# A change to a kernel

A Trainium2 kernel in raw Bass. Each change is traced through the code before it is run; then its result is given, and at the end why.

## The inputs

From the reference program:

~~~python
kernel_name = 'mk_xattn_ffn_d4_seqx_r8_6a3fd1'
~~~

The reference program's inputs, by name, type and shape:

~~~text
x: float32 [32, 128, 128]
ctx_1024: float32 [32, 120, 128]
mask_BxSxS2_ff1: float32 [32, 128, 120]
mask_BxS2_ff1: float32 [32, 120]
mask_BxS2_ik0: int32 [32, 120]
mask_Bx1xSxS2_bk1: bool [32, 1, 128, 120]
L0_xattn_Wk: float32 [128, 128]
L0_xattn_Wv: float32 [128, 128]
L0_xattn_bv: float32 [128]
L0_xattn_Wq: float32 [128, 128]
L0_xattn_bq: float32 [128]
L0_xattn_Wo: float32 [128, 128]
L0_xattn_bo: float32 [128]
L0_ffn_w_router: float32 [128, 8]
L0_ffn_w_gating: float32 [128, 8]
L0_ffn_w_gate: float32 [8, 128, 512]
L0_ffn_w_up: float32 [8, 128, 512]
L0_ffn_w_down: float32 [8, 512, 128]
L1_xattn_W_k: float32 [128, 128]
L1_xattn_b_k: float32 [128]
L1_xattn_W_o: float32 [128, 128]
L1_xattn_b_o: float32 [128]
L1_ffn_w_gate: float32 [384, 128]
L1_ffn_w_up: float32 [384, 128]
L1_ffn_w_down: float32 [128, 384]
L2_xattn_Wq: float32 [128, 128]
L2_xattn_bq: float32 [128]
L2_xattn_Wk: float32 [128, 128]
L2_xattn_bk: float32 [128]
L2_xattn_Wv: float32 [128, 128]
L2_xattn_bv: float32 [128]
L2_xattn_Wo: float32 [128, 128]
L2_xattn_bo: float32 [128]
L2_ffn_ln1_w: float32 [128]
L2_ffn_ln1_b: float32 [128]
L2_ffn_ln2_w: float32 [128]
L2_ffn_ln2_b: float32 [128]
L2_ffn_w_qkv: float32 [128, 384]
L2_ffn_b_qkv: float32 [384]
L2_ffn_w_o: float32 [128, 128]
L2_ffn_b_o: float32 [128]
L2_ffn_w_gate: float32 [128, 8]
L2_ffn_w1: float32 [8, 128, 512]
L2_ffn_b1: float32 [8, 512]
L2_ffn_w2: float32 [8, 512, 128]
L2_ffn_b2: float32 [8, 128]
L3_xattn_wq_w: float32 [128, 128]
L3_xattn_wq_b: float32 [128]
L3_xattn_wk_w: float32 [128, 128]
L3_xattn_wk_b: float32 [128]
L3_xattn_wv_w: float32 [128, 128]
L3_xattn_wv_b: float32 [128]
L3_xattn_wo_w: float32 [128, 128]
L3_xattn_wo_b: float32 [128]
L3_ffn_w_gate: float32 [512, 128]
L3_ffn_w_up: float32 [512, 128]
L3_ffn_w_down: float32 [128, 512]
~~~

## The kernel

This version passes the check below. Parts that the changes do not touch are left out, as marked.

~~~python
import numpy as np
import concourse.bass as bass
from concourse import mybir
from contextlib import ExitStack
F32, BF16, F16 = mybir.dt.float32, mybir.dt.bfloat16, mybir.dt.float16
I32, I16, U8 = mybir.dt.int32, mybir.dt.int16, mybir.dt.uint8
ALU, ACT, AX = mybir.AluOpType, mybir.ActivationFunctionType, mybir.AxisListType
B, S, D, KEYS = 32, 128, 128, 120
QUAD = 4
TURNS = B // QUAD
TOK = QUAD * S
HEADS, DH = 16, 8
PER = 4
GROUPS = HEADS // PER
# ... lines 15 to 19 left out
SMALL = {}
def _column(name, width):
    SMALL[name] = (sum(w for _, w in SMALL.values()), width)
# ... lines 23 to 31 left out
SMALL_WIDTH = sum(w for _, w in SMALL.values())
FIRST_WIDTH = SMALL["spread"][0]
class Tally:
    def __init__(self, sem, per, credit=0):
        self.sem, self.per, self.credit = sem, per, credit
    def at(self, turn, n):
        assert n + 1 + self.credit > 0
        return turn * self.per + (n + 1 + self.credit)
class Chain:
    def __init__(self, eng, sem, per=0):
        self.eng, self.sem, self.per, self.n, self.turn = eng, sem, per, 0, 0
# ... lines 43 to 47 left out
        self.turn, self.n = turn, 0
class Core:
    def __init__(self, nc, ctx, ins, outs):
        self.nc, self.ins, self.outs = nc, ins, outs
        def sb(name, shape, dt=F32):
            return ctx.enter_context(nc.sbuf_tensor(name, shape, dt))
# ... lines 54 to 58 left out
        self.small = sb("small", [128, SMALL_WIDTH])
        self.arena = sb("arena", [128, 3 * F0 * (E + 1)])
        self.ident16 = sb("ident16", [128, 128], BF16)
        self.ones_row = sb("ones_row", [1, S])
        self.wide = sb("wide", [128, 12288])
        self.psum = ctx.enter_context(nc.psum_tensor("banks", [128, 8 * 512], F32))
        self.bank = [self.psum[:, i * 512:(i + 1) * 512] for i in range(8)]
        self.raw_by_key = sb("raw_by_key", [KEYS, B], I32)
        self.by_key_in = ctx.enter_context(nc.semaphore("by_key_in"))
        self.fold, self.selector = sb("fold", [128, 32]), sb("selector", [128, 8, 128], BF16)
        self.ones16 = sb("ones16", [128, 128], BF16)
        self.blank = self.wide[:, 11520:11520 + ROW]
        self.blank_made = ctx.enter_context(nc.semaphore("blank_made"))
# ... lines 72 to 77 stand in the diff
        self.wide_in = ctx.enter_context(nc.semaphore("wide_in"))
        self.w1_in = sb("w1_in", [128, 36, 32])
        self.w1_sem = ctx.enter_context(nc.semaphore("w1_in_sem"))
        self.arena2_in = ctx.enter_context(nc.semaphore("arena2_in"))
        self.inner = self.wide[:, 0:B * D].rearrange("p (b d) -> p b d", b=B)
        self.w3_in = sb("w3_in", [128, 3, F0])
        self.w3_sem = ctx.enter_context(nc.semaphore("w3_in_sem"))
        self.masks_made = ctx.enter_context(nc.semaphore("masks_made"))
        self.masks_logged = ctx.enter_context(nc.semaphore("masks_logged"))
        self.seq_mask, self.seq_shut = self.wide[0:B, 11776:11776 + KEYS], self.wide[0:B, 12032:12032 + KEYS]
        self.seq_in = ctx.enter_context(nc.semaphore("seq_in"))
        self.seq_log = nc.dram_tensor("seq_log", (B, KEYS), F32).ap()
    def w(self, name, rows=128):
        at, width = SMALL[name]
        return self.small[0:rows, at:at + width]
class PartSemaphores:
    def __init__(self, nc, ctx):
        self.nc, self.taken = nc, []
        ctx.callback(self.give_back)
    def __call__(self, name):
        self.taken.append(self.nc.alloc_semaphore(name=name))
# ... lines 99 to 105 left out
        sem = PartSemaphores(nc, ctx)
# ... lines 107 to 165 left out
        self.i, self.own, self.before, self.steps = i, own, before, steps
    def runs(self, k):
        return self.own if k >= 0 else self.before
    def at(self, tally, k):
        if k + 1 + tally.credit > 0:
            return tally.at(self.i, k)
        return tally.at(self.i - 1, k + tally.per)
# ... lines 173 to 177 left out
def wait_apart(eng, sem, value, apart):
    eng.wait_ge(sem, value)
    eng.sem_inc(apart, 1)
def mask_loads(c, eng):
    eng.dma_start(c.wide[:, 3840:7680], c.ins["cell_mask"]).then_inc(c.wide_in, 16)
    eng.dma_start(c.seq_mask[:, :], c.ins["seq_mask"].rearrange("o (b k) -> (o b) k", k=KEYS)).then_inc(c.wide_in, 16)
def later_loads(c, eng):
    w1 = c.w1_in[:, :, :].rearrange("p b w -> p (b w)")
    for k, x in enumerate(("up", "gate")):
        eng.dma_start(w1[:, k * F1:(k + 1) * F1].rearrange("p (c i) -> p c i", c=F1 // 128),
                      c.ins[f"L1_ffn_w_{x}"].rearrange("(c p) i -> p c i", p=128)).then_inc(c.w1_sem, 16)
    eng.dma_start(w1[:, 2 * F1:], c.ins["L1_ffn_w_down"]).then_inc(c.w1_sem, 16)
    for k, x in enumerate(("gate", "up")):
        eng.dma_start(c.w3_in[:, k, :].rearrange("p (c i) -> p c i", c=FC),
                      c.ins[f"L3_ffn_w_{x}"].rearrange("(c p) i -> p c i", p=128)).then_inc(c.w3_sem, 16)
# ... lines 193 to 198 stand in the diff
    eng.dma_start(every, c.blank[:, :].unsqueeze(1).broadcast_to([128, every.shape[1], ROW])).then_inc(c.blanked, 16)
def one_head(c, n, masked, scale):
    nc = c.nc
    WK = QUAD * KEYS
    with ExitStack() as ctx:
        def sb(name, shape, dt=F32):
            return ctx.enter_context(nc.sbuf_tensor(f"{n}_{name}", shape, dt))
# ... lines 206 to 208 left out
        xn, xnT = sb("xn", [S, QUAD, D]), sb("xnT", [D, 2, TOK])
        ctxT, kT = sb("ctxT", [D, 2, WK]), sb("kT", [D, WK])
        qT = None if masked else sb("qT", [D, TOK])
        V = sb("V", [KEYS, 2, QUAD, D])
# ... lines 213 to 216 left out
        sums, rcp = sb("sums", [S, QUAD]), sb("rcp", [S, QUAD])
# ... lines 218 to 222 left out
        k_done, kT_made, v_done, v_made = sem("k_done"), sem("kT_made"), sem("v_done"), sem("v_made")
        q_done, q_made, s_done, s_read = sem("q_done"), sem("q_made"), sem("s_done"), sem("s_read")
        topped, maxed, exped, summed, pn_made = sem("topped"), sem("maxed"), sem("exped"), sem("summed"), sem("pn_made")
# ... lines 226 to 228 left out
        X_T, Q_BANK, SCORES, RESULT, P_T, PV, K_BANK, V_BANK = c.bank
        def runs(t):
            return 0 <= t < TURNS
# ... lines 232 to 303 left out
            def output_bias():
                parts, rest, bo = bo_work[:, 0:3, :], bo_rest[:, :], c.w(n + "_bo", 3)
                setup.link(v.tensor_copy(parts[:, 0, :], bo))
                setup.link(v.tensor_tensor(rest, bo, parts[:, 0, :], ALU.subtract))
                setup.link(v.tensor_copy(parts[:, 1, :], rest))
                setup.link(v.tensor_tensor(parts[:, 2, :], rest, parts[:, 1, :], ALU.subtract))
                row = [c.w("ident", 3)[:, k:k + 1] for k in range(3)]
                setup.link(v.tensor_scalar(bo_parts[:, :], parts[:, 0, :], row[0], None, ALU.mult))
                for k in (1, 2):
                    setup.link(v.scalar_tensor_tensor(out=bo_parts[:, :], in0=parts[:, k, :], scalar=row[k],
                                                      in1=bo_parts[:, :], op0=ALU.mult, op1=ALU.add))
                dve.sem_inc(bo_made, 1)
# ... lines 316 to 440 left out
    v, part = c.nc.vector, slice(turn * (QUAD * KEYS), (turn + 1) * (QUAD * KEYS))
    shut, cell = c.wide[:, 0:3840], c.wide[:, 3840:7680]
# ... lines 443 to 463 left out
    place = loaded[:, e * cols:(e + 1) * cols]
# ... lines 465 to 477 left out
def experts(c, n, second):
# ... lines 479 to 481 left out
    with ExitStack() as ctx:
        def sb(name, shape, dt=F32):
            return ctx.enter_context(nc.sbuf_tensor(f"{n}_{name}", shape, dt))
# ... lines 485 to 670 left out
        MASK_STEPS = (18, 26)
# ... lines 672 to 784 left out
TILE, ROW = 256, D + 2
MAX_TILES = 2 * B * S // TILE + E - 1
NOWHERE = 2 ** 20
def top_two_experts(c, n):
    nc = c.nc
    CAP = B * S
    PART = 8
    PARTS = B // PART
    with ExitStack() as ctx:
        def sb(name, shape, dt=F32):
            return ctx.enter_context(nc.sbuf_tensor(f"{n}_{name}", shape, dt))
# ... lines 796 to 800 left out
        rows = [c.wide[:, B * D:B * D + B * ROW].rearrange("s (b w) -> s b w", b=B), sb("rows", [S, B, ROW])[:, :, :]]
# ... lines 802 to 809 left out
        place, index = sb("place", [S, 2, PART]), sb("index", [S, PARTS, 2, PART], I32)
        base, earlier, steps = sb("base", [S, E]), sb("earlier", [S, S], BF16), sb("steps", [S, S])
# ... lines 812 to 837 left out
        block = ctx.enter_context(nc.Block())
        X_BANK, Y_BANK, DOWN = c.bank[0], c.bank[1], c.bank[2:4]
        UP = [c.psum[:, (4 + 2 * k) * 512:(6 + 2 * k) * 512] for k in range(2)]
        STEPS = MAX_TILES + 3
        def runs(t):
            return 0 <= t < MAX_TILES
        def wide(ap):
# ... lines 845 to 850 stand in the diff
                if t == 0:
                    sp.wait_ge(scattered, 16 * 2 * B)
# ... lines 853 to 1155 left out
def ffn1(c):
# ... lines 1157 to 1160 left out
    with ExitStack() as ctx:
        def sb(name, shape, dt=F32):
            return ctx.enter_context(nc.sbuf_tensor(f"G1_{name}", shape, dt))
# ... lines 1164 to 1201 left out
        def runs(t):
            return 0 <= t < TURNS
# ... lines 1204 to 1433 left out
def many_heads(c, n, own, mask):
    nc = c.nc
    NK = S if own else KEYS
    STEPS = 2 * QUAD
    HALF = HEADS // 2
    scale = 1.0 if mask == "pairs" else DH ** -0.5
    with ExitStack() as ctx:
        def sb(name, shape, dt=F32):
            return ctx.enter_context(nc.sbuf_tensor(f"{n}_{name}", shape, dt))
# ... lines 1443 to 1449 left out
        halves = sb("halves", [D, 2, 2, TOK], F16)
        QS, KS = sb("QS", [128, 2, GROUPS, TOK], F16), sb("KS", [128, 2, GROUPS, QUAD * NK], F16)
        V = sb("V", [NK, 2, QUAD, HEADS, 32])
# ... lines 1453 to 1456 left out
        rcp = sb("rcp", [S, 2, HALF])
        bo_work, bo_rest, bo_parts = sb("bo_work", [3, 3, D], BF16), sb("bo_rest", [3, D]), sb("bo_parts", [3, D], BF16)
        out, outT = sb("out", [S, 2, HEADS, DH]), sb("outT", [D, 2, S])
        spread = c.w("spread").bitcast(F16).rearrange("d (w g p) -> d w g p", w=4, g=GROUPS)
        if mask:
            shut = c.wide[:, B * (D + KEYS):B * (D + KEYS) + B * KEYS // 2].bitcast(BF16)
            words = B * KEYS // (4 if mask == "pairs" else 1)
            raw_words = c.wide[:, B * D:B * D + words].bitcast(I32)
            raw = c.wide[:, B * D:B * D + words].bitcast(U8 if mask == "pairs" else I32)
        MASK_IN = 64 if mask == "keys" else 16
        if mask == "keys":
            shut_by_key = sb("shut_by_key", [KEYS, B])
        shifted, rooted = sem("shifted"), sem("rooted")
        rooted_twice = sem("rooted_twice")
        mask_in, mask_made, v_ready = sem("mask_in"), sem("mask_made"), sem("v_ready")
# ... lines 1472 to 1490 stand in the diff
        normed = Tally(sem("normed"), QUAD)
        projected = Tally(sem("projected"), ITEMS, ITEMS - FROM_KEYS)
        xnT_made = Tally(sem("xnT_made"), 1)
        high_made = Tally(sem("high_made"), 2)
        low_made = Tally(sem("low_made"), 2)
        qk_made = Tally(sem("qk_made"), 2 * GROUPS, 2 * GROUPS)
        v_made = Tally(sem("v_made"), 1)
        scored = Tally(sem("scored"), STEPS)
        maxed = Tally(sem("maxed"), STEPS, 1)
# ... lines 1500 to 1503 left out
        exped = Tally(sem("exped"), STEPS, 1)
# ... lines 1505 to 1508 left out
        out_made = Tally(sem("out_made"), STEPS, 1)
# ... lines 1510 to 1515 left out
        S_BANKS, ST_BANKS, OT_BANK, TAIL, SIDE, PROJ = c.psum[:, 0:1024], c.psum[:, 1024:2048], *c.bank[4:8]
        O_TURNED, RESULT = TAIL[:, 0:2 * S], TAIL[:, 2 * S:3 * S]
        OUT_TURNED, NEG_TURNED = OT_BANK[:, 2 * S:3 * S], OT_BANK[:, 3 * S:4 * S]
        class Slot:
# ... lines 1520 to 1524 left out
            def runs(self, k):
                return self.attend if k >= 0 else self.finish
            def at(self, tally, k):
                if k + 1 + tally.credit > 0:
                    return tally.at(self.turn, k)
                return tally.at(self.turn - 1, k + tally.per)
            def place(self, k):
                return 1 - self.parity if k >= 0 else self.parity
            def rows(self, t, i):
                j = 2 * ((t % STEPS + 1) // 2 % 2) + i
                return j, slice(32 * j, 32 * j + 32)
# ... lines 1536 to 1538 left out
            def lead(self, t):
                return LEAD[t] if self.project else None
            def trail(self, t):
                return TRAIL[t] if self.project else None
# ... lines 1543 to 1545 left out
        FIRST = Slot(0, 0, True, False, False)
        FIRST_ORDER = [X_T, KEYS_, QUERIES, VALUES, *K, *Q]
        FIRST_BANK = {X_T: 6, KEYS_: 0, QUERIES: 7, VALUES: 1, K[0]: 2, K[1]: 3, K[2]: 4, K[3]: 5,
                      Q[0]: 0, Q[1]: 1, Q[2]: 6, Q[3]: 7}
        def place_of(item, slot):
            if slot is FIRST:
                return c.bank[FIRST_BANK[item]]
            return SIDE if item in IN_SIDE else PROJ
        def nth(item, slot):
            return (FIRST_ORDER if slot is FIRST else ORDER).index(item)
        def nth_whole(item, slot):
            return [x for x in (FIRST_ORDER if slot is FIRST else ORDER) if x in (QUERIES, KEYS_)].index(item)
        def taken(item, s):
            if item == X_T:
                return xnT_made.sem, xnT_made.at(s, 0)
            if item in (QUERIES, KEYS_):
                return low_made.sem, low_made.at(s, NTH_WHOLE[item])
            if item == VALUES:
                return v_made.sem, v_made.at(s, 0)
            return qk_made.sem, qk_made.at(s, NTH_SPREAD[item])
# ... lines 1566 to 1655 left out
        def _(dve):
# ... lines 1657 to 1680 left out
            def low_parts(slot, item):
                if item in (QUERIES, KEYS_):
                    k, bias, width = (0, "_bq", TOK) if item == QUERIES else (1, "_bk", QUAD * NK)
                    dve.wait_ge(high_made.sem, high_made.at(slot.s, nth_whole(item, slot)))
                    nc.vector.scalar_tensor_tensor(out=halves[:, k, 1, 0:width], in0=place_of(item, slot)[:, 0:width], scalar=c.w(n + bias),
                                                   in1=halves[:, k, 0, 0:width], op0=ALU.add, op1=ALU.subtract
                                                   ).then_inc(low_made.sem, 1)
            def values(slot):
                dve.wait_ge(projected.sem, projected.at(slot.s, nth(VALUES, slot)))
                nc.vector.tensor_tensor(
                    V[:, slot.parity, :, :, 0:DH], place_of(VALUES, slot)[0:NK, :].rearrange("k (b h d) -> k b h d", b=QUAD, h=HEADS),
                    c.w(n + "_bv", NK).rearrange("k (h d) -> k h d", h=HEADS).unsqueeze(1).broadcast_to([NK, QUAD, HEADS, DH]),
                    ALU.add).then_inc(v_made.sem, 1)
            def run(slot):
                for t in range(slot.steps):
                    if t >= 1:
                        low_parts(slot, slot.trail(t - 1))
                    u = t - 4
                    if slot.runs(u):
                        b, half = u // 2, slot.rows(u, 0)[0] // 2
                        dve.wait_ge(o_turned.sem, slot.at(o_turned, u))
                        if u % 2 == 0:
                            dve.wait_ge(out_turned.sem, slot.at(out_turned, b - 2))
# ... lines 1704 to 1717 stand in the diff
                                                ).then_inc(added.sem, 1)
                    if slot.runs(t):
                        dve.wait_ge(scored.sem, slot.at(scored, t))
                        by_head = S_BANKS.rearrange("q (i w) -> q i w", i=2)[:, :, 0:GROUPS * NK]
                        nc.vector.tensor_reduce(neg_max[:, :], by_head.rearrange("q i (g k) -> q i g k", g=GROUPS), AX.X,
                                                ALU.max, negate=True).then_inc(maxed.sem, 1)
                        if slot.s == 1 and t == 0:
                            dve.wait_ge(parts_clear, 1)
                        four = neg_max[:, :].unsqueeze(1).broadcast_to([S, 4, HALF])
                        dve.wait_ge(neg_turned.sem, slot.at(neg_turned, t - 1))
                        dve.wait_ge(maxed.sem, slot.at(maxed, t))
                        nc.vector.tensor_copy(neg_parts[:, :, 0:HALF], four).then_inc(high_part.sem, 1)
                        dve.wait_ge(high_part.sem, slot.at(high_part, t))
                        nc.vector.tensor_tensor(neg_parts[:, :, HALF:2 * HALF], four, neg_parts[:, :, 0:HALF], ALU.subtract
                                                ).then_inc(low_part.sem, 1)
                    if done is not None:
                        dve.wait_ge(added.sem, slot.at(added, done))
                        nc.vector.bn_stats(stats6, h)
                        if own:
                            nc.vector.tensor_tensor(X, X, h, ALU.add)
                    if slot.norms and 3 <= t < 3 + QUAD:
                        if t == 3:
                            dve.wait_ge(projected.sem, projected.at(slot.s, nth(X_T, slot)))
# ... lines 1741 to 1747 stand in the diff
            def output_bias():
                parts, rest, bo = bo_work[:, 0:3, :], bo_rest[:, :], c.w(n + "_bo", 3)
                setup.link(nc.vector.tensor_copy(parts[:, 0, :], bo))
                setup.link(nc.vector.tensor_tensor(rest, bo, parts[:, 0, :], ALU.subtract))
                setup.link(nc.vector.tensor_copy(parts[:, 1, :], rest))
                setup.link(nc.vector.tensor_tensor(parts[:, 2, :], rest, parts[:, 1, :], ALU.subtract))
                row = [c.w("ident", 3)[:, k:k + 1] for k in range(3)]
                setup.link(nc.vector.tensor_scalar(bo_parts[:, :], parts[:, 0, :], row[0], None, ALU.mult))
                for k in (1, 2):
                    setup.link(nc.vector.scalar_tensor_tensor(out=bo_parts[:, :], in0=parts[:, k, :], scalar=row[k],
                                                              in1=bo_parts[:, :], op0=ALU.mult, op1=ALU.add))
                dve.sem_inc(bo_made, 1)
            for b in range(QUAD):
                norm(0, b)
            if own:
                output_bias()
# ... lines 1764 to 1766 left out
            if mask:
                dve.wait_ge(mask_in, MASK_IN)
            if mask == "keys":
                nc.vector.tensor_scalar(shut[:, :], raw, 0.0, SHUT, ALU.is_equal, ALU.mult).then_inc(mask_made, 1)
                make_selector(c, setup)
# ... lines 1772 to 1777 stand in the diff
                dve.wait_ge(c.by_key_in, 16)
                nc.vector.tensor_scalar(shut_by_key[:, :], c.raw_by_key[:, :], 0.0, SHUT, ALU.is_equal, ALU.mult
                                        ).then_inc(mask_made, 1)
            for item in (Q[1], Q[3]):
                dve.wait_ge(projected.sem, projected.at(0, nth(item, FIRST)))
                nc.vector.tensor_copy(QS[:, 0, item[1], :], place_of(item, FIRST)[:, :]).then_inc(qk_made.sem, 1)
            dve.wait_ge(projected.sem, projected.at(0, nth(X_T, FIRST)))
            for b in range(QUAD):
                norm(1, b)
            if own:
                for b in range(QUAD):
                    norm_once(FIRST, b)
            slots(run)
        @block.tensor
# ... lines 1792 to 1805 stand in the diff
                        last = nc.tensor.transpose(dst[:, b * S:(b + 1) * S], xn[:, b, :], c.w("ident"))
                elif item in (QUERIES, KEYS_):
                    if item == QUERIES and slot is FIRST and scale != 1.0:
                        pe.wait_ge(scaled_w, 2)
                    if item == QUERIES or own:
                        pe.wait_ge(xnT_made.sem, xnT_made.at(s, 0))
                    else:
# ... lines 1813 to 1830 stand in the diff
                for t in range(slot.steps):
                    b = slot.batch(t, 7)
                    if b is not None:
                        pe.wait_ge(outT_made.sem, slot.at(outT_made, b))
# ... lines 1835 to 1841 stand in the diff
                            last = nc.tensor.matmul(RESULT, c.ones16[0:3, :], bo_parts[:, :], start=False, stop=True)
# ... lines 1843 to 1850 stand in the diff
                        pe.wait_ge(out_made.sem, slot.at(out_made, u - 1))
                        if slot.batch(t - 1, 7) is not None:
                            pe.wait_ge(added.sem, slot.at(added, slot.batch(t - 1, 7)))
# ... lines 1854 to 1857 left out
                    if b is not None:
                        pe.wait_ge(out_made.sem, slot.at(out_made, 2 * b + 1))
                        nc.tensor.transpose(OUT_TURNED, out[:, b % 2, :, :].rearrange("q h d -> q (h d)"), c.w("ident")
                                            ).then_inc(out_turned.sem, 1)
                    if slot.runs(t - 1):
                        pe.wait_ge(low_part.sem, slot.at(low_part, t - 1))
                        if not slot.runs(t - 4) and slot.runs(t - 2):
# ... lines 1865 to 1887 stand in the diff
                                j, rows = slot.rows(t, i)
# ... lines 1889 to 1899 stand in the diff
                                j, rows = slot.rows(t, i)
                                last = nc.tensor.matmul(S_BANKS[:, i * 512 + g * NK:i * 512 + (g + 1) * NK],
                                                        QS[rows, here, g, b * S:(b + 1) * S], KS[rows, here, g, b * NK:(b + 1) * NK],
                                                        start=(g == 0 and not mask), stop=(g == GROUPS - 1), skip_group_check=True)
                        last.then_inc(scored.sem, 1)
                    u = t - 2
                    if slot.runs(u):
                        b, place = u % STEPS // 2, slot.place(u)
                        pe.wait_ge(negT_made.sem, slot.at(negT_made, u))
                        if mask != "pairs":
                            pe.wait_ge(exped.sem, slot.at(exped, u - 1))
                        for g in range(GROUPS):
                            for i in range(2):
                                j, rows = slot.rows(u, i)
                                nc.tensor.matmul(ST_BANKS[0:NK, i * 512 + g * S:i * 512 + (g + 1) * S],
                                                 KS[rows, place, g, b * NK:(b + 1) * NK], QS[rows, place, g, b * S:(b + 1) * S],
                                                 start=(g == 0 and mask != "pairs"), stop=False, skip_group_check=True)
                        for g in range(GROUPS):
                            for i in range(2):
                                j, rows = slot.rows(u, i)
                                last = nc.tensor.matmul(ST_BANKS[0:NK, i * 512 + g * S:i * 512 + (g + 1) * S],
# ... lines 1921 to 1926 stand in the diff
                        pe.wait_ge(exped.sem, slot.at(exped, u))
                        if u == 0:
                            pe.wait_ge(v_made.sem, v_made.at(slot.turn, 0))
# ... lines 1930 to 1933 left out
                            pe.wait_ge(negT_made.sem, slot.at(negT_made, t - 1))
                        elif slot.batch(t, 6) is not None:
# ... lines 1936 to 1954 stand in the diff
        c.nc.tensor.matmul(bank[:, :].rearrange("p (k s) -> p k s", k=4), c.ident16[:, :],
                           c.ident16[:, :].unsqueeze(1).broadcast_to([S, 4, S]), start=True, stop=True)
def make_selector(c, chain):
# ... lines 1958 to 1960 left out
    chain.link(v.tensor_copy(c.selector[:, :, :], c.fold[:, 0:8].unsqueeze(2).broadcast_to([128, 8, 128])))
def ffn3(c):
# ... lines 1963 to 1966 left out
    with ExitStack() as ctx:
        def sb(name, shape, dt=F32):
            return ctx.enter_context(nc.sbuf_tensor(f"G3_{name}", shape, dt))
# ... lines 1970 to 2179 left out
    small = np.zeros((128, SMALL_WIDTH), np.float32)
    def put(name, rows, value):
        at, width = SMALL[name]
# ... lines 2183 to 2186 left out
    spread = np.zeros((128, 4, GROUPS, 128), np.float16)
# ... lines 2188 to 2245 left out
    ins = {k: nc.dram_tensor(f"in_{k}", v.shape, mybir.dt.from_np(v.dtype), kind="ExternalInput").ap()
           for k, v in arrays.items()}
# ... lines 2248 to 2251 left out
~~~

## The check

Each version is built for the chip and then run in the instruction-level simulator with its race detector on. The run must end, and the outputs must be finite and agree with the reference within bounds. A version can fail by a data race, a semaphore race, a deadlock, NaN or inf, wrong values, a read of memory that it has not written, or a refusal by the build. The simulator fills memory that was never written with NaN and refuses most reads of bytes that still belong to an earlier tile.

## Change 1, to the kernel above

~~~diff
--- before.py
+++ after.py
@@ -72,6 +72,7 @@
         self.blanked = ctx.enter_context(nc.semaphore("blanked"))
         self.by_expert = nc.dram_tensor("by_expert", (E * B * S + TILE, ROW), F32).ap()
         self.results = nc.dram_tensor("results", (2 * B * S, D), F32).ap()
+        self.spread_in = ctx.enter_context(nc.semaphore("spread_in"))
         self.rest_in = ctx.enter_context(nc.semaphore("rest_in"))
         self.apart = ctx.enter_context(nc.semaphore("apart"))
         self.arena_in = ctx.enter_context(nc.semaphore("arena_in"))
@@ -193,6 +194,14 @@
     eng.dma_start(c.w3_in[:, 2, :], c.ins["L3_ffn_w_down"]).then_inc(c.w3_sem, 16)
     eng.dma_start(c.raw_by_key[:, :], c.ins["mask2"].rearrange("o (b k) -> k (o b)", k=KEYS), allow_slow_non_contiguous=True
                   ).then_inc(c.by_key_in, 16)
+def neighbours_together(c, eng):
+    at, width = SMALL["spread"]
+    part = lambda ap: ap.rearrange("d (w g j x) -> d w g j x", w=4, g=GROUPS, j=GROUPS)
+    for g in range(GROUPS):
+        rows = slice(32 * g, 32 * g + 32)
+        for w in range(4):
+            eng.dma_start(part(c.w("spread"))[rows, w, g, :, :], part(c.ins["small"][:, at:at + width])[rows, w, :, g, :]
+                          ).then_inc(c.spread_in, 16)
 def blank_table(c, eng):
     eng.wait_ge(c.blank_made, 2)
     every = c.by_expert.rearrange("(k p) w -> p k w", p=128)
@@ -845,6 +854,7 @@
             return ap.unsqueeze(2).broadcast_to([S, ap.shape[1], E])
         @block.sync
         def _(sp):
+            neighbours_together(c, sp)
             sp.wait_ge(tables_made, 1)
             for t in range(MAX_TILES):
                 at = sp.value_load(tiles[0:1, 1, t:t + 1], min_val=0, max_val=E * CAP)
@@ -1472,19 +1482,28 @@
         scaled_w, parts_clear, bo_made = sem("scaled_w"), sem("parts_clear"), sem("bo_made")
         X_T, QUERIES, KEYS_, VALUES = "X_T", "QUERIES", "KEYS", "VALUES"
         Q, K = [("Q", g) for g in range(GROUPS)], [("K", g) for g in range(GROUPS)]
-        if own:
-            LEAD = (None, None, None, Q[0], Q[2], K[0], K[2], K[3])
-            TRAIL = (X_T, QUERIES, KEYS_, VALUES, Q[1], Q[3], K[1], None)
+        neighbours, vector_bias = mask == "pairs", not own
+        PAIRS = {2: (Q[0], Q[1]), 3: (Q[2], Q[3]), 5: (K[0], K[1]), 6: (K[2], K[3])} if neighbours else {}
+        if neighbours:
+            LEAD = (X_T, None, None, Q[1], Q[3], None, K[1], K[3])
+            TRAIL = (QUERIES, KEYS_, Q[0], Q[2], VALUES, K[0], K[2], None)
+            IN_SIDE, IN_PROJ = [X_T, KEYS_, Q[0], Q[2], K[0], K[2]], [QUERIES, Q[1], Q[3], VALUES, K[1], K[3]]
+            ORDER = [X_T, QUERIES, KEYS_, *Q, VALUES, *K]
         else:
-            LEAD = (None, None, K[0], K[1], K[2], K[3], Q[2], None)
-            TRAIL = (KEYS_, X_T, QUERIES, VALUES, Q[0], Q[1], Q[3], None)
-        ORDER = [item for pair in zip(LEAD, TRAIL) for item in pair if item]
+            if own:
+                LEAD = (None, None, None, Q[0], Q[2], K[0], K[2], K[3])
+                TRAIL = (X_T, QUERIES, KEYS_, VALUES, Q[1], Q[3], K[1], None)
+            else:
+                LEAD = (None, None, K[0], K[1], K[2], K[3], Q[2], None)
+                TRAIL = (KEYS_, X_T, QUERIES, VALUES, Q[0], Q[1], Q[3], None)
+            IN_SIDE, IN_PROJ = [item for item in LEAD if item], [item for item in TRAIL if item]
+            ORDER = [item for pair in zip(LEAD, TRAIL) for item in pair if item]
         NTH = {item: k for k, item in enumerate(ORDER)}
         SPREAD_ORDER = [item for item in ORDER if item in Q + K]
         NTH_SPREAD = {item: k for k, item in enumerate(SPREAD_ORDER)}
         WHOLE_ORDER = [item for item in ORDER if item in (QUERIES, KEYS_)]
         NTH_WHOLE = {item: k for k, item in enumerate(WHOLE_ORDER)}
-        IN_SIDE, IN_PROJ = [item for item in LEAD if item], [item for item in TRAIL if item]
+        NEXT_TO_ANOTHER = [item for pair in PAIRS.values() for item in pair]
         ITEMS = len(ORDER)
         FROM_KEYS = max(NTH[KEYS_], NTH[VALUES])
         ctx_in = Tally(sem("ctx_in"), 16)
@@ -1704,14 +1723,18 @@
                         by_head = O_TURNED.rearrange("q (h w) -> q h w", h=HALF)
                         nc.vector.reciprocal(rcp[:, u % 2, :], by_head[:, :, DH]).then_inc(inverted.sem, 1)
                         dve.wait_ge(inverted.sem, slot.at(inverted, u))
-                        nc.vector.tensor_tensor(out[:, b % 2, half * HALF:(half + 1) * HALF, :], by_head[:, :, 0:DH],
-                                                rcp[:, u % 2, :].unsqueeze(2).broadcast_to([S, HALF, DH]), ALU.mult
-                                                ).then_inc(out_made.sem, 1)
+                        to = (out[:, b % 2, :, :].rearrange("q (g j) d -> q j g d", g=GROUPS) if neighbours
+                              else out[:, b % 2, :, :].rearrange("q (j g) d -> q j g d", g=GROUPS))
+                        nc.vector.tensor_tensor(
+                            to[:, 2 * half:2 * half + 2, :, :],
+                            by_head[:, :, 0:DH].rearrange("q (i g) d -> q i g d", g=GROUPS),
+                            rcp[:, u % 2, :].rearrange("q (i g) -> q i g", g=GROUPS).unsqueeze(3).broadcast_to([S, 2, GROUPS, DH]),
+                            ALU.mult).then_inc(out_made.sem, 1)
                     done = slot.batch(t, 7)
                     if done is not None:
                         X, stats6 = c.X[:, slot.turn * QUAD + done, :], c.stats6[:, slot.turn * QUAD + done, :]
                         dve.wait_ge(o_done.sem, slot.at(o_done, done))
-                        if not own:
+                        if vector_bias:
                             dve.wait_ge(biased.sem, slot.at(biased, done))
                         h = c.inner[:, slot.turn * QUAD + done, :] if own else X
                         nc.vector.tensor_tensor(h, normed_once[:, slot.place(done), done % QUAD, :] if own else X, RESULT, ALU.add
@@ -1741,7 +1764,7 @@
                         norm(slot.s + 1, t - 3)
                     if slot.project and own and t % 2 == 1:
                         norm_once(slot, t // 2)
-                    if slot.attend and not own and t % 2 == 0:
+                    if slot.attend and vector_bias and t % 2 == 0:
                         add_bias(slot, t // 2)
                     if slot.trail(t) == VALUES:
                         values(slot)
@@ -1772,6 +1795,8 @@
             if mask == "pairs":
                 nc.vector.tensor_scalar(shut[:, :], raw, SHUT, None, ALU.mult).then_inc(mask_made, 1)
             low_parts(FIRST, KEYS_)
+            if not own and not vector_bias:
+                output_bias()
             low_parts(FIRST, QUERIES)
             values(FIRST)
             if mask == "keys":
@@ -1792,14 +1817,39 @@
         def _(pe):
             for t in (projected, neg_turned, pv_done, o_turned, out_turned, o_done):
                 pe.sem_inc(t.sem, t.credit)
+            def bank_free(slot, item):
+                bank = IN_SIDE if item in IN_SIDE else IN_PROJ
+                if slot is not FIRST:
+                    if bank.index(item):
+                        pe.wait_ge(*taken(bank[bank.index(item) - 1], slot.s))
+                    elif slot.s > 1:
+                        pe.wait_ge(*taken(bank[-1], slot.s - 1))
+                    else:
+                        pe.wait_ge(qk_made.sem, qk_made.at(0, 2 * GROUPS - 1))
+            def spread_made(slot, items):
+                k = 0 if items[0] in Q else 1
+                width = QUAD * NK if k else TOK
+                for item in items:
+                    bank_free(slot, item)
+                pe.wait_ge(low_made.sem, low_made.at(slot.s, nth_whole(KEYS_ if k else QUERIES, slot)))
+                if slot is FIRST and k == 1 and neighbours:
+                    pe.wait_ge(c.spread_in, 16 * 4 * GROUPS)
+                if slot is FIRST and Q[1] in items:
+                    pe.wait_ge(v_made.sem, v_made.at(0, 0))
+                for half in range(2):
+                    for item in items:
+                        g = item[1]
+                        rows = slice(32 * g, 32 * g + 32) if neighbours else slice(0, D)
+                        last = nc.tensor.matmul(place_of(item, slot)[:, 0:width], spread[rows, 2 * k + half, g, :],
+                                                halves[rows, k, half, 0:width], start=(half == 0), stop=(half == 1))
+                        if half == 1:
+                            last.then_inc(projected.sem, 1)
             def item_made(slot, item):
+                if item in Q + K:
+                    spread_made(slot, [item])
+                    return
                 s, dst = slot.s, place_of(item, slot)
-                if slot is not FIRST:
-                    bank = IN_SIDE if item in IN_SIDE else IN_PROJ
-                    if bank.index(item):
-                        pe.wait_ge(*taken(bank[bank.index(item) - 1], s))
-                    elif s > 1:
-                        pe.wait_ge(*taken(bank[-1], s - 1))
+                bank_free(slot, item)
                 if item == X_T:
                     for b in range(QUAD):
                         pe.wait_ge(normed.sem, normed.at(s, b))
@@ -1813,18 +1863,10 @@
                         pe.wait_ge(ctx_in.sem, ctx_in.at(s, 15))
                     w, src, width = ("_wq", xnT, TOK) if item == QUERIES else ("_wk", keysT, QUAD * NK)
                     last = nc.tensor.matmul(dst[:, 0:width], c.w(n + w), src[:, :], start=True, stop=True)
-                elif item == VALUES:
+                else:
                     for b in range(QUAD):
                         last = nc.tensor.matmul(dst[0:NK, b * D:(b + 1) * D], keysT[:, b * NK:(b + 1) * NK],
                                                 c.w(n + "_wv"), start=True, stop=True)
-                else:
-                    k, g, width = (0, item[1], TOK) if item in Q else (1, item[1], QUAD * NK)
-                    pe.wait_ge(low_made.sem, low_made.at(s, nth_whole(KEYS_ if k else QUERIES, slot)))
-                    if slot is FIRST and item == Q[1]:
-                        pe.wait_ge(v_made.sem, v_made.at(0, 0))
-                    for half in range(2):
-                        last = nc.tensor.matmul(dst[:, 0:width], spread[:, 2 * k + half, g, :], halves[:, k, half, 0:width],
-                                                start=(half == 0), stop=(half == 1))
                 last.then_inc(projected.sem, 1)
             def run(slot):
                 here = slot.place(0)
@@ -1835,7 +1877,7 @@
                         if slot.runs(t - 5):
                             pe.wait_ge(out_made.sem, slot.at(out_made, t - 5))
                         pe.wait_ge(added.sem, slot.at(added, b - 1))
-                        if own:
+                        if not vector_bias:
                             nc.tensor.matmul(RESULT, outT[:, b % 2, :], c.w(n + "_wo"), start=True, stop=False)
                             if slot.s == 1 and b == 0:
                                 pe.wait_ge(bo_made, 1)
@@ -1843,8 +1885,25 @@
                         else:
                             last = nc.tensor.matmul(RESULT, outT[:, b % 2, :], c.w(n + "_wo"), start=True, stop=True)
                         last.then_inc(o_done.sem, 1)
-                    if slot.lead(t):
+                    if slot.lead(t) and slot.lead(t) not in NEXT_TO_ANOTHER:
                         item_made(slot, slot.lead(t))
+                    u = t - 2
+                    if mask == "pairs" and slot.runs(u):
+                        pe.wait_ge(exped.sem, slot.at(exped, u - 1))
+                        at = (slot.turn * QUAD + u // 2) * NK
+                        for i in range(2):
+                            nc.tensor.matmul(ST_BANKS[0:NK, i * 512:(i + 1) * 512].rearrange("k (g q) -> k g q", g=GROUPS),
+                                             shut[:, at:at + NK], c.ident16[:, :].unsqueeze(1).broadcast_to([S, GROUPS, S]),
+                                             start=True, stop=False, skip_group_check=True)
+                    if mask == "pairs" and slot.runs(t):
+                        if t == 0 and slot.s == 1:
+                            pe.wait_ge(mask_made, 1)
+                        pe.wait_ge(maxed.sem, slot.at(maxed, t - 1))
+                        at = (slot.turn * QUAD + t // 2) * NK
+                        for i in range(2):
+                            nc.tensor.matmul(S_BANKS[:, i * 512:i * 512 + GROUPS * NK].rearrange("q (g k) -> q g k", g=GROUPS),
+                                             c.ident16[:, :], shut[:, at:at + NK].unsqueeze(1).broadcast_to([S, GROUPS, NK]),
+                                             start=True, stop=False, skip_group_check=True)
                     u = t - 4
                     if slot.runs(u):
                         pe.wait_ge(oT_made.sem, slot.at(oT_made, u))
@@ -1865,23 +1924,16 @@
                             pe.wait_ge(negT_made.sem, slot.at(negT_made, t - 2))
                         nc.tensor.matmul(NEG_TURNED, neg_parts[:, :, :].rearrange("q f w -> q (f w)"), c.ident16[:, :],
                                          start=True, stop=True, skip_group_check=True).then_inc(neg_turned.sem, 1)
-                    u = t - 2
-                    if mask == "pairs" and slot.runs(u):
-                        pe.wait_ge(exped.sem, slot.at(exped, u - 1))
-                        at = (slot.turn * QUAD + u // 2) * NK
-                        for i in range(2):
-                            nc.tensor.matmul(ST_BANKS[0:NK, i * 512:(i + 1) * 512].rearrange("k (g q) -> k g q", g=GROUPS),
-                                             shut[:, at:at + NK], c.ident16[:, :].unsqueeze(1).broadcast_to([S, GROUPS, S]),
-                                             start=True, stop=False, skip_group_check=True)
                     if slot.runs(t):
                         b = t // 2
                         if t == 0:
                             pe.wait_ge(qk_made.sem, qk_made.at(slot.turn, 2 * GROUPS - 1))
                             if slot.s == 1:
                                 pe.wait_ge(v_made.sem, v_made.at(0, 0))
-                            if mask and slot.s == 1:
-                                pe.wait_ge(mask_made, 2 if mask == "keys" else 1)
-                        pe.wait_ge(maxed.sem, slot.at(maxed, t - 1))
+                            if mask == "keys" and slot.s == 1:
+                                pe.wait_ge(mask_made, 2)
+                        if mask != "pairs":
+                            pe.wait_ge(maxed.sem, slot.at(maxed, t - 1))
                         at = (slot.turn * QUAD + b) * NK
                         if mask == "keys":
                             for i in range(2):
@@ -1889,11 +1941,6 @@
                                 nc.tensor.matmul(S_BANKS[:, i * 512:i * 512 + GROUPS * NK].rearrange("q (g k) -> q g k", g=GROUPS),
                                                  c.ones16[32 * j:32 * j + 1, :],
                                                  shut[32 * j:32 * j + 1, at:at + NK].unsqueeze(1).broadcast_to([1, GROUPS, NK]),
-                                                 start=True, stop=False, skip_group_check=True)
-                        if mask == "pairs":
-                            for i in range(2):
-                                nc.tensor.matmul(S_BANKS[:, i * 512:i * 512 + GROUPS * NK].rearrange("q (g k) -> q g k", g=GROUPS),
-                                                 c.ident16[:, :], shut[:, at:at + NK].unsqueeze(1).broadcast_to([S, GROUPS, NK]),
                                                  start=True, stop=False, skip_group_check=True)
                         for g in range(GROUPS):
                             for i in range(2):
@@ -1921,6 +1968,8 @@
                                                         c.selector[rows, i * GROUPS + g, 0:NK], negT[rows, u % 2, :],
                                                         start=False, stop=(g == GROUPS - 1), skip_group_check=True)
                         last.then_inc(shifted_down.sem, 1)
+                    if slot.project and t in PAIRS:
+                        spread_made(slot, PAIRS[t])
                     u = t - 3
                     if slot.runs(u):
                         b = u % STEPS // 2
@@ -1936,19 +1985,22 @@
                             pe.wait_ge(outT_made.sem, slot.at(outT_made, slot.batch(t, 6)))
                         for i in range(2):
                             for g in range(GROUPS):
+                                j = slot.rows(u, i)[0]
                                 last = nc.tensor.matmul(OT_BANK[32 * g:32 * g + 32, i * S:(i + 1) * S],
-                                                        V[:, slot.place(u), b, GROUPS * slot.rows(u, i)[0] + g, :],
+                                                        V[:, slot.place(u), b, GROUPS * g + j if neighbours else GROUPS * j + g, :],
                                                         PT[:, u % 2, (i * GROUPS + g) * S:(i * GROUPS + g + 1) * S], start=True, stop=True)
                         last.then_inc(pv_done.sem, 1)
-                    if slot.trail(t):
+                    if slot.trail(t) and slot.trail(t) not in NEXT_TO_ANOTHER:
                         item_made(slot, slot.trail(t))
                     if not slot.project:
                         if t == 0:
                             pe.wait_ge(*taken(IN_PROJ[-1], TURNS - 1))
                         keep_warm(c, PROJ, 2)
             keep_warm(c, PROJ, 8)
-            for item in FIRST_ORDER:
+            for item in FIRST_ORDER if not neighbours else (X_T, KEYS_, QUERIES, VALUES):
                 item_made(FIRST, item)
+            for group in (K, Q[0:2], Q[2:4]) if neighbours else ():
+                spread_made(FIRST, group)
             slots(run)
 def keep_warm(c, bank, count):
     for k in range(count):
~~~

### Trace

Step 1, the hunks in order.
- `Core` gains a semaphore `spread_in`.
- `neighbours_together` adds 16 DMAs that rewrite the `spread` columns of `small` from `ins["small"]`; `top_two_experts` issues them first on SP.
- The tables `LEAD`, `TRAIL`, `IN_SIDE`, `IN_PROJ`, `ORDER` get a third form for `mask == "pairs"`, with `PAIRS`, `NEXT_TO_ANOTHER` and `vector_bias`.
- DVE's normalising multiply writes `out` through a 4-D view; bias conditions are renamed.
- PE gets `bank_free` and `spread_made`, with 32-row matmuls for pairs.
- PE's two pairs-mask matmuls (`ST_BANKS`, `S_BANKS`) move earlier, with their waits.
- PE's V index changes; the FIRST loop is split into singles and groups.

Step 2, the DMA contents. `spread` is [128, 4, 4, 128] f16, so 1024 fp32 columns; with w=4, g=4, j=4, x is 16 fp32 = 32 f16 = 64 bytes. In the old layout tile g, block j holds head 4j+g, as the old V index `GROUPS * slot.rows(u, i)[0] + g` says. The DMA puts source `[rows, w, :, g, :]` at `[rows, w, g, :, :]`: new tile g, block j is old tile j, block g, head 4g+j. That head's inputs are d = 8(4g+j)..+7, inside rows 32g..32g+31. For g=3, j=3: d=120..127, inside 96..127. The rows kept are exactly those used. Rows outside keep old values in tile g, but `spread[rows, ...]` never reads them. Shapes are [32,4,16] on both sides, last dim contiguous.

Step 3, does the consumer wait for all of them? 16 DMAs times 16 = 256; `pe.wait_ge(c.spread_in, 16 * 4 * GROUPS)` is 256. The Trainium skill's DMA page warns against a partial count on a shared semaphore; this is the full total. It stands before the K group in FIRST; Q groups and later slots follow on the same PE. No printed reader of `spread` lies inside `top_two_experts`. The call order is left out. `raw_by_key` comes from `mask2`, so the keys attention looks like layer 2's, ahead of that layer's feed-forward, and pairs after it. The printed lines agree with that reading but do not prove it.

Step 4, heads through the chain. QS/KS tile g, rows j now hold head 4g+j. PV takes `GROUPS * g + j`. The `O_TURNED` head order is i*4+g. DVE's view for pairs is "(g j) d -> q j g d", sliced 2*half..2*half+1, and j = 2*half+i, so head 4g+j lands at 8(4g+j). For half=1, i=1, g=0 this is head 3, offset 24. The other form gives 4j+g as before. The multiply has free dims 2, 4, 8: three free dims, within the 4-D layout with the partition. One input is PSUM, the other SBUF `rcp`; legal.

Step 5, row tiles and PSUM. Matmuls of K=32 start at 0/32/64/96. Can two row tiles write one bank together? K[0..3] in FIRST go to banks 2,3,4,5; Q0,Q1 to 0,1; Q2,Q3 to 6,7. In slots each pair is (SIDE, PROJ): bank 6 and bank 7. Both halves of one item use the same row tile, so no bank sees two row tiles within a group. Each bank has its own `first_mm`, and half 1 accumulates where half 0 set bits.

Step 6, bank reuse in FIRST. Bank 0 (KEYS) is freed by low_made(QUERIES), which counts after KEYS. Bank 1 has the `v_made` wait, kept by `Q[1] in items`. Bank 6 is freed by the xnT_made wait at QUERIES; bank 7 by low_made. `projected` increments follow X_T, KEYS, QUERIES, VALUES, K0..K3, Q0..Q3, equal to `FIRST_ORDER`.

Step 7, slot order. Issue: t=0 X_T, QUERIES; t=1 KEYS; t=2 Q0,Q1; t=3 Q2,Q3; t=4 VALUES; t=5 K0,K1; t=6 K2,K3. This equals `ORDER`, so the counts name the right item. SIDE sees X_T, KEYS, Q0, Q2, K0, K2, and PROJ the other six, in list order. At t=2, Q0 waits low_made(KEYS), which DVE gives at the start of its step 2 from `trail(1)`. At t=3, Q2 and Q3 wait qk_made of Q0 and Q1. If ScalarE reads LEAD and after it TRAIL in each step, copies run Q0 (trail 2), Q1 (lead 3), Q2, Q3, K0, K1, K2, K3: the same order as `SPREAD_ORDER`. The ScalarE copy loop is left out, including whether it takes X_T from LEAD and where the lead copy stands against the oT copy, which would need pv_done issued after the pair.

Step 8, the mask matmuls before their old waits. `S_BANKS` is banks 0,1, where FIRST put Q0 and Q1. In slot 1, t=0, the mask matmul now precedes the printed `qk_made.at(slot.turn, 2 * GROUPS - 1)`. Could it overwrite unread projections? Its predecessor is `item_made(slot, X_T)`, whose `bank_free` meets index 0, s=1, and waits `qk_made.at(0, 7)` = 7+1+8 = 16. All eight copies are done, DVE's Q1 and Q3 included. VALUES in bank 1 was waited through v_made. `mask_made` 1 is waited too.

Step 9, could the earlier waits deadlock? PE step t waits maxed(t-1). DVE reaches that after scored(t-1), o_turned(t-5), o_done and inverted, all from PE steps up to t-1. The other early wait, exped(t-3), needs shifted_down(t-3), from PE step t-1. Only a ScalarE order that puts negT(t-1) ahead of exped(t-3) would close a cycle; that order is left out, and negT(t-2) is needed by PE for shifted_down(t-2) one step later. For u=-1, `at` is (4*turn-1)*120, the last batch of the previous turn, as before. No other matmul touches those banks between mask and scores, so the bits survive.

Step 10, buffers written earlier or later. Finishing work reads QS/KS at `parity` until t=1 (u=-1); Q0 is issued at t=2 after that. PV reads V at `parity` until t=2; VALUES is issued at t=4. `halves` for QUERIES of the next slot is written after its projection, which PE finishes after this slot's spreads. `xn` is guarded by `projected.at(slot.s, nth(X_T, slot))` at t=3. The credit becomes 12-7=5, still derived from the same formula. In the last slot `taken(IN_PROJ[-1], TURNS - 1)` is K3, PROJ's last use.

Step 11, the weighing. `vector_bias` equals `not own`, so the bias paths are unchanged and `output_bias` is never run twice. No certain fault stands. The riskiest access is the early `S_BANKS` mask write over FIRST's banks, closed by `pe.wait_ge(qk_made.sem, qk_made.at(0, 2 * GROUPS - 1))`. The remaining doubt is a hang through the unprinted ScalarE order. The forecast is a pass.

Verdict before the run: it passes the check (chance of passing: 77 in 100).

### Result

The version passed the check. It also gave the right result on a Trainium2 chip.

## Why change 1 passed

A near version failed with a data race:

~~~text
PsumBankConflict: PSUM bank conflict (core 0): Activation READ(banks) and the earlier PE WRITE(banks) both use PSUM bank 0, partitions 0-31, and nothing orders them: the earlier instruction is PE instruction #11789 and engine Activation is only synchronized with PE instructions through #11782.
Prior Instruction I-29089 :  PE Matmult wait:S[X3_maxed]>=1 out=[dt.float32@banks_set:[[4096, 128], [1, 480]]] in=[dt.bfloat16@wide_set+15872:[[24576, 128], [0, 4], [1, 120]], dt.bfloat16@ident16_set:[[128, 128], [1, 128]]] start_tensor_calc=True stop_tensor_calc=False tile_size=(128, 128) tile_position=(0, 0) 
[cut]
~~~

From that version to this one (the hunks that bear on the fault; 12 others are left out):

~~~diff
--- before.py
+++ after.py
@@ -1473,11 +1483,20 @@
         X_T, QUERIES, KEYS_, VALUES = "X_T", "QUERIES", "KEYS", "VALUES"
         Q, K = [("Q", g) for g in range(GROUPS)], [("K", g) for g in range(GROUPS)]
-        if own:
-            LEAD = (None, None, None, Q[0], Q[2], K[0], K[2], K[3])
-            TRAIL = (X_T, QUERIES, KEYS_, VALUES, Q[1], Q[3], K[1], None)
+        neighbours, vector_bias = mask == "pairs", not own
+        PAIRS = {2: (Q[0], Q[1]), 3: (Q[2], Q[3]), 5: (K[0], K[1]), 6: (K[2], K[3])} if neighbours else {}
+        if neighbours:
+            LEAD = (X_T, None, None, Q[1], Q[3], None, K[1], K[3])
+            TRAIL = (QUERIES, KEYS_, Q[0], Q[2], VALUES, K[0], K[2], None)
+            IN_SIDE, IN_PROJ = [X_T, KEYS_, Q[0], Q[2], K[0], K[2]], [QUERIES, Q[1], Q[3], VALUES, K[1], K[3]]
+            ORDER = [X_T, QUERIES, KEYS_, *Q, VALUES, *K]
         else:
-            LEAD = (None, None, K[0], K[1], K[2], K[3], Q[2], None)
-            TRAIL = (KEYS_, X_T, QUERIES, VALUES, Q[0], Q[1], Q[3], None)
-        ORDER = [item for pair in zip(LEAD, TRAIL) for item in pair if item]
+            if own:
+                LEAD = (None, None, None, Q[0], Q[2], K[0], K[2], K[3])
+                TRAIL = (X_T, QUERIES, KEYS_, VALUES, Q[1], Q[3], K[1], None)
+            else:
+                LEAD = (None, None, K[0], K[1], K[2], K[3], Q[2], None)
+                TRAIL = (KEYS_, X_T, QUERIES, VALUES, Q[0], Q[1], Q[3], None)
+            IN_SIDE, IN_PROJ = [item for item in LEAD if item], [item for item in TRAIL if item]
+            ORDER = [item for pair in zip(LEAD, TRAIL) for item in pair if item]
         NTH = {item: k for k, item in enumerate(ORDER)}
         SPREAD_ORDER = [item for item in ORDER if item in Q + K]
@@ -1793,12 +1818,37 @@
             for t in (projected, neg_turned, pv_done, o_turned, out_turned, o_done):
                 pe.sem_inc(t.sem, t.credit)
+            def bank_free(slot, item):
+                bank = IN_SIDE if item in IN_SIDE else IN_PROJ
+                if slot is not FIRST:
+                    if bank.index(item):
+                        pe.wait_ge(*taken(bank[bank.index(item) - 1], slot.s))
+                    elif slot.s > 1:
+                        pe.wait_ge(*taken(bank[-1], slot.s - 1))
+                    else:
+                        pe.wait_ge(qk_made.sem, qk_made.at(0, 2 * GROUPS - 1))
+            def spread_made(slot, items):
+                k = 0 if items[0] in Q else 1
+                width = QUAD * NK if k else TOK
+                for item in items:
+                    bank_free(slot, item)
+                pe.wait_ge(low_made.sem, low_made.at(slot.s, nth_whole(KEYS_ if k else QUERIES, slot)))
+                if slot is FIRST and k == 1 and neighbours:
+                    pe.wait_ge(c.spread_in, 16 * 4 * GROUPS)
+                if slot is FIRST and Q[1] in items:
+                    pe.wait_ge(v_made.sem, v_made.at(0, 0))
+                for half in range(2):
+                    for item in items:
+                        g = item[1]
+                        rows = slice(32 * g, 32 * g + 32) if neighbours else slice(0, D)
+                        last = nc.tensor.matmul(place_of(item, slot)[:, 0:width], spread[rows, 2 * k + half, g, :],
+                                                halves[rows, k, half, 0:width], start=(half == 0), stop=(half == 1))
+                        if half == 1:
+                            last.then_inc(projected.sem, 1)
             def item_made(slot, item):
+                if item in Q + K:
+                    spread_made(slot, [item])
+                    return
                 s, dst = slot.s, place_of(item, slot)
-                if slot is not FIRST:
-                    bank = IN_SIDE if item in IN_SIDE else IN_PROJ
-                    if bank.index(item):
-                        pe.wait_ge(*taken(bank[bank.index(item) - 1], s))
-                    elif s > 1:
-                        pe.wait_ge(*taken(bank[-1], s - 1))
+                bank_free(slot, item)
                 if item == X_T:
                     for b in range(QUAD):
@@ -1844,5 +1886,5 @@
                             last = nc.tensor.matmul(RESULT, outT[:, b % 2, :], c.w(n + "_wo"), start=True, stop=True)
                         last.then_inc(o_done.sem, 1)
-                    if slot.lead(t):
+                    if slot.lead(t) and slot.lead(t) not in NEXT_TO_ANOTHER:
                         item_made(slot, slot.lead(t))
                     u = t - 2
~~~

The riskiest place is the early mask matmul into `S_BANKS` (banks 0 and 1) at slot 1, t=0. `FIRST_BANK` puts `Q[0]` in bank 0, and the printed DVE copies take only `Q[1]` and `Q[3]`, so ScalarE likely copies `Q[0]`.

In the kernel before the change the mask stood after `qk_made.at(slot.turn, 2 * GROUPS - 1)`. The near version had already moved it ahead of that wait. Both of its tables began with `None` in `LEAD`, and its first trailing item came after the mask, so only `maxed` and `mask_made` stood in front.

The message shows it: `wait:S[X3_maxed]>=1` is `maxed.at(0, -1)` = 1, so t=0 of the first turn. It writes 480 columns of bank 0, and Activation is synchronized with PE only through #11782. Seven matmuls on from `Q[0]`'s second one, past two each for `Q[1]`, `Q[2]`, `Q[3]`, gives #11789, so the unordered read is likely that copy.

Here `LEAD[0]` is `X_T`, issued before the mask. Its `bank_free` has index 0 and s=1 and waits `qk_made.at(0, 2 * GROUPS - 1)`, that is 16, all eight copies plus the credit. The deciding rule, from the PSUM skill page and the message, is that two engines on one bank and quadrant need an order.

The trace in hindsight. Step 8 decided it: it asked whether the mask could overwrite unread projections, and closed it with the 16 of `qk_made`; the near run shows that very conflict.

Step 9 is false in "Only a ScalarE order that puts negT(t-1) ahead of exped(t-3) would close a cycle". A ScalarE copy of a pair issued in PE step t, ahead of exped(t-3), would close one as well, since `spread_made(slot, PAIRS[t])` follows that early wait. Its list of what DVE needs for maxed(t-1) is also off: `inverted` is raised by DVE's own `reciprocal`, not by a PE step, and the `high_made` wait in `low_parts` is missing.

Step 3 (call order), step 7 (ScalarE's copy order) and step 9 (no hang) rested on left-out lines. The pass settles all three for the simulator, and the right result on the chip agrees.

To carry over. When a PSUM write is moved ahead of waits in a loop body, check the first trip: which copies of prologue data still read those banks, and which remaining wait on the writing engine covers them.
